# A change to a kernel

A Trainium2 kernel in raw Bass. Each change is traced through the code before it is run; then its result is given, and at the end why.

## The inputs

From the reference program:

~~~python
kernel_name = 'mk_conv_preact_d4_conv_nchw128_2e9b8b'
~~~

The reference program's inputs, by name, type and shape:

~~~text
x: float32 [1, 128, 96, 96]
L0_conv_qkv_w: float32 [384, 1, 3, 3]
L0_conv_qkv_b: float32 [384]
L0_conv_proj_w: float32 [128, 128, 1, 1]
L0_conv_proj_b: float32 [128]
L1_conv_conv_w: float32 [128, 128, 9]
L1_conv_gamma: float32 [128]
L1_conv_beta: float32 [128]
L1_conv_run_mean: float32 [128]
L1_conv_run_var: float32 [128]
L2_conv_weight: float32 [128, 128, 3, 3]
L2_conv_bias: float32 [128]
L3_conv_feat_s: float32 [8, 128, 32, 32]
L3_conv_w_atten: float32 [128, 128]
L3_conv_w_fsm: float32 [128, 128]
L3_conv_w_off: float32 [128, 256]
L3_conv_w_cm: float32 [216, 128, 3, 3]
L3_conv_b_cm: float32 [216]
L3_conv_w_dcn: float32 [128, 128, 3, 3]
L3_conv_b_dcn: float32 [128]
~~~

## The kernel

This version passes the check below. Parts that the changes do not touch are left out, as marked.

~~~python
from contextlib import ExitStack
import numpy as np
import concourse.bass as bass
from concourse import mybir
ALU = mybir.AluOpType
ACT = mybir.ActivationFunctionType
AX = mybir.AxisListType
F32 = mybir.dt.float32
BF16 = mybir.dt.bfloat16
C, H, W = 128, 96, 96
PIX = H * W
PW = W + 2
ROWS = 4
STEPS = H // ROWS
HEADS, HD, KS = 8, 16, 8
SUB = 48
QR, QC = 4, 8
# ... lines 18 to 24 stand in the diff
RP = W + 8
FH = 32
WA, WB = FH, 4
WSTEP = WB - 1
WINS = -(-(FH - 1) // WSTEP)
WK = WA * WB
FPW = WSTEP * WINS + 1
ROUND = 1.5 * 2 ** 23
DG, TAPS = 8, 9
SAMP = DG * TAPS
TILES = PIX // 128
CH = 6
PARTS = 8
# ... lines 38 to 41 left out
def attention_masks():
    row = np.full((C, TR, KR), 0.0, np.float32)
    col = np.full((C, TC, KC), 0.0, np.float32)
    for t in range(TR):
        for a in range(QR):
            start = min(max(QR * t + a - 3, 0), SUB - KS)
            for r in range(KR):
                if not start <= QR * t - PADK + r < start + KS:
                    row[a, t, r] = FAR
    for t in range(TC):
        for a in range(QC):
            start = min(max(QC * t + a - 3, 0), SUB - KS)
            for r in range(KC):
                if not start <= QC * t - 3 + r < start + KS:
# ... lines 56 to 62 left out
def shape_constants():
    p = np.arange(C)
    out = {}
    out["ident"] = np.eye(C, dtype=np.float32)
# ... lines 67 to 69 left out
    out["headq"] = (p[:, None] // HD == np.arange(HEADS)[None, :]).astype(np.float32) * HD ** -0.5
# ... lines 71 to 79 left out
CONSTS = ["ident", "gmean", "own3", "headq", "mrow", "mcol", "inrow", "incol", "basey", "basex", "iota"]
CWIDTH = dict(ident=C, gmean=C, own3=3 * C, headq=HEADS, mrow=TR * KR, mcol=TC * KC, inrow=C, incol=C,
# ... lines 82 to 84 left out
def build_program(nc, d, consts, out):
    with ExitStack() as ctx:
# ... lines 87 to 90 left out
        X = sb("X", [C, PIX])
        pad = sb("pad", [C, H * RP])
        work = sb("work", [C, 22000])
# ... lines 94 to 97 left out
        sqT = sb("sqT", [C, 5, C])
        Fwin = sb("Fwin", [WK, DG, WINS, CPG])
        cst = sb("cst", [C, sum(CWIDTH.values())])
        vec = sb("vec", [C, 12])
        mrow16 = sb("mrow16", [C, TR, KR], BF16)
        mcol16 = sb("mcol16", [C, TC, KC], BF16)
# ... lines 104 to 109 left out
        ps = ctx.enter_context(nc.psum_tensor("ps", [C, 8, 512], F32))
        off = 0
        con = {}
        for name in CONSTS:
            con[name] = cst[:, off:off + CWIDTH[name]]
            off += CWIDTH[name]
        ident = con["ident"]
# ... lines 117 to 120 left out
        at = 0
        for name, n in (("w1", 1152), ("w2", 1152), ("wd", 1152), ("cma", 1152), ("cmb", 1152), ("fsm", C),
                        ("att", C), ("off", 2 * C), ("proj", C), ("qkv", 3 * C * 9)):
            raw[name] = pad[:, at:at + n]
            at += n
        Q = work[:, 0:PIX]
        Qr = Q.rearrange("p (h w) -> p h w", w=W)
        kP = work[:, PIX:PIX + KPH * KPW].rearrange("p (h w) -> p h w", w=KPW)
        o2 = PIX + KPH * KPW
        vP = work[:, o2:o2 + KPH * KPW].rearrange("p (h w) -> p h w", w=KPW)
        o3 = o2 + KPH * KPW
        qkvT = work[:, o3:o3 + 9 * 3 * C].rearrange("p (t o) -> p t o", t=9)
        fs = work[:, 0:8 * FH * FH].rearrange("p (b n) -> p b n", b=8)
        Fpad = work[:, 8192:8192 + FH * FPW].rearrange("p (h w) -> p h w", w=FPW)
        wdr = work[:, 9600:9600 + 1152]
        Fcut = work[:, 10752:10752 + WINS * WK].rearrange("p (w k) -> p w k", w=WINS)
        Fmap = sb("Fmap", [C, FH * FH])
        ao = [0]
        def carve(n, base=pad):
            v = base[:, ao[0]:ao[0] + n]
# ... lines 141 to 155 stand in the diff
        cd = work[:, 5120:5120 + H * FH].rearrange("p (h w) -> p h w", w=FH)
        xg = [work[:, 8192 + 384 * i:8192 + 384 * (i + 1)] for i in range(2)]
        fa = [work[:, 8960 + 384 * i:8960 + 384 * (i + 1)] for i in range(2)]
        NS = TILES * SAMP
        UL, VL, MS, WI = (work[:, i * NS:(i + 1) * NS] for i in range(4))
        flat1 = w1T[:].rearrange("p a b -> p (a b)")
        flat2 = w2T[:].rearrange("p a b -> p (a b)")
        oms = [flat1[:, 384 * i:384 * (i + 1)] for i in range(2)]
        yx = flat2[:, 0:432].rearrange("p (a n) -> p a n", a=2)
        ee = flat2[:, 432:864].rearrange("p (a n) -> p a n", a=2)
        sg = flat1[:, 768:984]
        wja = work[:, 4 * NS:4 * NS + 216]
        uv = work[:, 4 * NS + 216:4 * NS + 648].rearrange("p (a n) -> p a n", a=2)
        ma = work[:, 4 * NS + 648:4 * NS + 864]
        ao[0] = 0
        HU = [carve(SAMP * WA).rearrange("p (s a) -> p s a", a=WA) for _ in range(2)]
        DV = carve(SAMP * WB)
        HV = [carve(SAMP * WB).rearrange("p (s a) -> p s a", a=WB) for _ in range(2)]
        PR = [carve(CH * WK) for _ in range(2)]
        PTS = [carve(384) for _ in range(4)]
        val0 = carve(SAMP * CPG)
        mst = carve(SAMP)
        orelu = carve(128)
        assert ao[0] <= H * RP
        val = [val0, work[:, 4 * NS:4 * NS + SAMP * CPG]]
        valT = flat1
        flatc = wcmT[:].rearrange("p a b -> p (a b)")
        GM = [flat2[:, 0:CH * WINS * CPG], flatc[:, 0:CH * WINS * CPG]]
        OH = flatc[:, CH * WINS * CPG:CH * WINS * CPG + SAMP * WINS]
# ... lines 185 to 197 stand in the diff
            for src, dst in (("w1", w1T), ("w2", w2T)):
                v = raw[src].rearrange("p (c t) -> p c t", t=9)
                for j in range(3):
                    jobs.append(([(v[:, :, 3 * j + i], 128 * i) for i in range(3)],
                                 dst[:, 3 * j:3 * j + 3, :].rearrange("p a b -> p (a b)"), C, 384))
            for j in range(3):
                jobs.append(([(wdr[:, 128 * (3 * j + i):128 * (3 * j + i + 1)], 128 * i) for i in range(3)],
                             wdT[:, 3 * j:3 * j + 3, :].rearrange("p a b -> p (a b)"), C, 384))
            va = raw["cma"].rearrange("p (c t) -> p c t", t=9)
            vb = raw["cmb"].rearrange("p (c t) -> p c t", t=9)
            for j in range(5):
                ts = [t for t in (2 * j, 2 * j + 1) if t < 9]
                src = []
                for n, t in enumerate(ts):
# ... lines 212 to 214 left out
            jobs.append(([(raw["proj"], 0), (raw["fsm"], 128), (raw["att"], 256)],
                         sqT[:, 0:3, :].rearrange("p a b -> p (a b)"), C, 384))
            jobs.append(([(ro[:, 0:C], 0), (ro[:, C:2 * C], 128)],
                         sqT[:, 3:5, :].rearrange("p a b -> p (a b)"), C, 256))
            for j in range(3):
                src = []
                ws = range(4 * j, min(4 * j + 4, WINS))
                for i, w in enumerate(ws):
                    src.append((Fcut[:, w, :], 128 * i))
                jobs.append((src, Fwin[:, :, ws[0]:ws[-1] + 1, :].rearrange("p g w c -> p w g c"), None,
                             128 * len(ws)))
            return jobs
        JOBS = weight_jobs()
        def first_job(t):
# ... lines 229 to 234 stand in the diff
                sp.sem_inc(S[n], 1)
            for h in range(4):
                sp.dma_start(X[:, 2304 * h:2304 * (h + 1)],
                             d["x"].rearrange("a c h w -> (a c) (h w)")[:, 2304 * h:2304 * (h + 1)]
                             ).then_inc(S["x_in"], 16)
            sp.dma_start(cst[:], consts).then_inc(S["c_in"], 16)
            sp.dma_start(fs, d["L3_conv_feat_s"].rearrange("b c h w -> c b (h w)")).then_inc(S["w_in"], 16)
            sp.dma_start(raw["qkv"], d["L0_conv_qkv_w"].rearrange("o a b c -> (o a b c)").partition_broadcast(C)
                         ).then_inc(S["w_in"], 16)
            sp.dma_start(raw["w1"], d["L1_conv_conv_w"].rearrange("o c t -> o (c t)")).then_inc(S["w_in"], 16)
            sp.dma_start(raw["w2"], d["L2_conv_weight"].rearrange("o c a b -> o (c a b)")).then_inc(S["w_in"], 16)
            sp.dma_start(raw["wd"], d["L3_conv_w_dcn"].rearrange("o c a b -> o (c a b)")).then_inc(S["w_in"], 16)
# ... lines 247 to 255 left out
            for i, n in enumerate(("L0_conv_proj_b", "L1_conv_gamma", "L1_conv_beta", "L1_conv_run_mean",
# ... lines 257 to 265 left out
        qb, kb, vb_ = vec[:, 0:1], vec[:, 1:2], vec[:, 2:3]
        pjb, gam, bet, rmean, rvar = (vec[:, i:i + 1] for i in range(3, 8))
        b2, bdc = vec[:, 8:9], vec[:, 9:10]
        T = lambda i, n=1: tiny[:, i:i + n]
        mv, t2, gm, nv, var, sd, rstd, nb = T(0, 2), T(2, 2), T(4, 2), T(6), T(7), T(8), T(9), T(10)
        s3, b3, gapn, att, att1 = T(11), T(12), T(13), T(14), T(15)
        lv, lsd, lrs, lsc, lsh = T(16), T(17), T(18), T(19), T(20)
        DVE_ROWS = 60
        @block.gpsimd
        def _(g):
            g.wait_ge(S["raw_done"], 1)
            nc.gpsimd.memset(kP, 0.0)
# ... lines 278 to 299 stand in the diff
                nc.gpsimd.tensor_copy(mst, MS[:, bass.ts(t, SAMP)])
                nc.gpsimd.tensor_tensor(
                    DV.rearrange("p (s a) -> p s a", a=WB),
                    VL[:, bass.ts(t, SAMP)].unsqueeze(2).broadcast_to([C, SAMP, WB]),
                    con["iota"][:, 0:WB].unsqueeze(1).broadcast_to([C, SAMP, WB]),
                    ALU.subtract).then_inc(S["dv_ready"], 1)
            def row_offsets(t, par, j):
                nc.gpsimd.tensor_tensor(
                    HU[par][:, PS * j:PS * j + PS, :],
                    UL[:, bass.ds(t * SAMP + PS * j, PS)].unsqueeze(2).broadcast_to([C, PS, WA]),
                    con["iota"].unsqueeze(1).broadcast_to([C, PS, WA]), ALU.subtract).then_inc(S["du_ready"], 1)
            def masked_hat(t, par):
                g.wait_ge(S["v_hat"], t + 1)
                nc.gpsimd.tensor_tensor(HV[par], DV.rearrange("p (s a) -> p s a", a=WB),
                                        mst.unsqueeze(2).broadcast_to([C, SAMP, WB]), ALU.mult)
            def add_out(t, job):
                g.drain()
                g.wait_ge(S["t_ev"], job)
                xw = X[:, bass.ts(t, 128)]
                nc.gpsimd.tensor_tensor(xw, xw, orelu, ALU.add).then_inc(S["x_out"], 1)
            def tile(t, par, first=False, last=False):
# ... lines 321 to 323 left out
                for c in range(CHUNKS):
# ... lines 325 to 328 left out
                    sl = slice(CH * c, CH * c + CH)
                    nc.gpsimd.tensor_tensor(
                        PR[c % 2].rearrange("p (s a b) -> p s a b", a=WA, b=WB),
                        HU[par][:, sl, :].unsqueeze(3).broadcast_to([C, CH, WA, WB]),
                        HV[par][:, sl, :].unsqueeze(2).broadcast_to([C, CH, WA, WB]),
                        ALU.mult).then_inc(S["pr_ready"], 1)
                    if c == 0 and not last:
                        column_offsets(t + 1)
                    if 1 <= c <= PARTS and not last:
                        row_offsets(t + 1, 1 - par, c - 1)
                    if c == 4 and not last:
                        masked_hat(t + 1, 1 - par)
# ... lines 341 to 347 left out
            with g.Fori(0, (TILES - 2) // 2) as pair:
# ... lines 349 to 354 left out
        def _(act):
# ... lines 356 to 358 left out
            def gn_apply(n, dst):
                act.wait_ge(S["gn_scale"], n + 1)
                nc.scalar.activation(dst[:, DVE_ROWS:H, :], Xr[:, DVE_ROWS:H, :], ACT.Identity, scale=rstd,
# ... lines 362 to 364 left out
            for n, (src, dst, m, width) in enumerate(JOBS):
                act.wait_ge(S["wt_ps"], n + 1)
                if m is None:
                    sv = ps[:, n % 4, 0:width].rearrange("p (w g c) -> p w g c", g=DG, c=CPG)
                    for w in range(width // 128):
                        i = nc.scalar.activation(dst[:, w], sv[:, w], ACT.Copy)
                    i.then_inc(S["wt_ev"], 1)
                else:
                    nc.scalar.activation(dst, ps[:, n % 4, 0:width], ACT.Copy).then_inc(S["wt_ev"], 1)
            gn_root(0)
            act.wait_ge(S["raw_done"], 1)
            gn_apply(0, padm[:, 1:H + 1, 1:W + 1])
            act.wait_ge(S["zeroed"], 1)
            for n in range(12):
                i, kv = n // 2, n % 2
                act.wait_ge(S["kv_ps"], n + 1)
# ... lines 381 to 409 stand in the diff
            gn_apply(2, padm[:, 1:H + 1, 1:W + 1])
            gn_root(3)
            act.wait_ge(S["att_ps"], 1)
            nc.scalar.activation(att, ps[:, 7, 0:1], ACT.Sigmoid).then_inc(S["att_sg"], 1)
            act.wait_ge(S["y_ps"], 1)
            for hh in range(2):
                i = nc.scalar.activation(ys[:, 16 * hh:16 * hh + 16, :].rearrange("p a b -> p (a b)"),
                                         ps[:, 5 + hh, :], ACT.Copy, scale=2.0)
            i.then_inc(S["y_ev"], 1)
            with act.Fori(0, STEPS // 2) as r:
                for i in range(2):
                    n = r * 2 + i
                    act.wait_ge(S["fx"], 1 + r * 2)
                    act.wait_ge(S["fa_ps"], n + 1)
                    nc.scalar.activation(fa[i], ps[:, i, 0:384], ACT.Copy).then_inc(S["fa_ev"], 1)
            with act.Fori(0, STEPS) as r:
# ... lines 426 to 429 left out
                i.then_inc(S["om_ev"], 1)
                act.wait_ge(S["coord"], 1 + r)
                act.wait_ge(S["omt_xy"], 1 + r + 1)
# ... lines 433 to 436 left out
                i.then_inc(S["om_sig"], 1)
# ... lines 438 to 445 left out
            def row_hats(t, par, j):
                act.wait_ge(S["du_ready"], t * PARTS + (j + 1))
                i = hat(HU[par][:, PS * j:PS * j + PS, :].rearrange("p s a -> p (s a)"))
                if j == PARTS - 1:
                    i.then_inc(S["u_hat"], 1)
            def evac(job, dst, src):
                act.wait_ge(S["t_ps"], job + 1)
                nc.scalar.activation(dst, src, ACT.Copy).then_inc(S["t_ev"], 1)
# ... lines 454 to 456 left out
            def out_job(t, job, bank):
                if not (isinstance(t, int) and t == 0):
# ... lines 459 to 461 left out
            def tile(t, par, first=False, last=False):
                job = first_job(t)
                k = 0
                for c in range(CHUNKS):
# ... lines 466 to 478 left out
                    if 3 <= c < 3 + PARTS and not last:
                        row_hats(t + 1, 1 - par, c - 3)
# ... lines 481 to 484 left out
            with act.Fori(0, (TILES - 2) // 2) as pair:
# ... lines 486 to 493 left out
        def _(pe):
            mm = nc.tensor.matmul
            def gn_mean(n):
                pe.wait_ge(S["gn_stats"], n + 1)
                mm(ps[:, 7, 0:2], con["gmean"], t2, start=True, stop=True).then_inc(S["gn_mean"], 1)
# ... lines 499 to 501 left out
            for n, (src, dst, m, width) in enumerate(JOBS):
                if n >= 4:
                    pe.wait_ge(S["wt_ev"], n - 3)
                for s, col in src:
                    k = s.shape[0]
                    i = nc.tensor.transpose(ps[:, n % 4, col:col + k], s, ident[0:k, 0:k])
# ... lines 508 to 511 left out
            with pe.Fori(0, STEPS // 4) as r:
                for i in range(4):
                    pe.wait_ge(S["cv_ev"], 1 + r * 4)
                    for t in range(9):
                        m = mm(ps[:, i, 0:384], qkvT[:, t, 0:C],
                               padm[:, bass.ds(r * 16 + (4 * i + t // 3), ROWS), t % 3:t % 3 + W],
                               start=(t == 0), stop=(t == 8))
                    m.then_inc(S["cv_ps"], 1)
            for n in range(12):
                i, kv = n // 2, n % 2
                if n >= 4:
                    pe.wait_ge(S["kv_ev"], n - 3)
                for t in range(9):
                    a, b = 16 * i + t // 3, t % 3
# ... lines 526 to 600 stand in the diff
            pe.wait_ge(S["l1diag"], 1)
            def message(k, bank, src):
                mm(ps[:, bank, 0:W], shiftd[:], ones[:], start=True, stop=False)
                pe.wait_ge(S["row_new"], k)
                for t in range(9):
                    m = mm(ps[:, bank, 0:W], w1T[:, t, :], rows[:, src, t:t + W], start=False, stop=(t == 8))
                m.then_inc(S["row_ps"], 1)
            message(0, 0, slice(0, 1))
            with pe.Fori(0, (H - 2) // 2) as pair:
                i = pair * 2 + 1
                message(i, 1, bass.ds(i, 1))
                message(i + 1, 0, bass.ds(i + 1, 1))
            message(H - 1, 1, slice(H - 1, H))
            with pe.Fori(0, (H - 2) // 2) as pair:
                i = pair * 2 + 1
                message(i + (H - 1), 0, bass.ds(i * -1 + (H - 1), 1))
                message(i + H, 1, bass.ds(i * -1 + (H - 2), 1))
# ... lines 618 to 620 left out
            with pe.Fori(0, STEPS // 4) as r:
                for i in range(4):
                    pe.wait_ge(S["c2_x"], 1 + r * 4)
                    for t in range(9):
                        m = mm(ps[:, i, 0:384], w2T[:, t, :],
                               padm[:, bass.ds(r * 16 + (4 * i + t // 3), ROWS), t % 3:t % 3 + W],
                               start=(t == 0), stop=(t == 8))
                    m.then_inc(S["c2_ps"], 1)
            for hh in range(2):
                m = mm(ps[:, 5 + hh, :], sqT[:, 4, :], Fmap[:, 512 * hh:512 * hh + 512], start=True, stop=True)
# ... lines 631 to 633 left out
            mm(ps[:, 7, 0:1], sqT[:, 2, :], gapn, start=True, stop=True).then_inc(S["att_ps"], 1)
            def arm(n, i):
                pe.wait_ge(S["xg_ready"], n + 1)
                mm(ps[:, i, 0:384], sqT[:, 1, :], xg[i], start=True, stop=True).then_inc(S["fa_ps"], 1)
            def off1(n, i):
                pe.wait_ge(S["fa_ev"], n + 1)
                mm(ps[:, 2 + i, 0:384], sqT[:, 3, :], fa[i], start=True, stop=True).then_inc(S["of_ps"], 1)
            arm(0, 0)
            with pe.Fori(0, (STEPS - 2) // 2) as pair:
# ... lines 643 to 651 left out
            with pe.Fori(0, STEPS) as r:
                pe.wait_ge(S["om_ev"], 1 + r)
                for hf in range(2):
                    for t in range(9):
                        m = mm(ps[0:108, hf, 0:384], wcmT[:, t, 108 * hf:108 * hf + 108],
                               padm[:, bass.ds(r * ROWS + t // 3, ROWS), t % 3:t % 3 + W],
                               start=(t == 0), stop=(t == 8))
                m.then_inc(S["om_ps"], 1)
                pe.wait_ge(S["om_sig"], 1 + r)
                pe.wait_ge(S["omt_xy"], 1 + r)
                pe.wait_ge(S["om_ev"], 1 + r + 1)
                for i in range(3):
                    for hf in range(2):
                        m = nc.tensor.transpose(
                            ps[:, 2 + i // 2, 256 * (i % 2) + 108 * hf:256 * (i % 2) + 108 * hf + 108],
                            oms[hf][0:108, 128 * i:128 * i + 128], ident[0:108, 0:108])
                m.then_inc(S["omt_ps"], 1)
            def turn(job, k, srcs, rows_out):
                if not (isinstance(job, int) and job + k < 2):
                    pe.wait_ge(S["t_ev"], job + (k - 1))
                for j, s in enumerate(srcs):
                    i = nc.tensor.transpose(ps[0:rows_out, 6 + k % 2, 128 * j:128 * j + 128], s, ident)
                return i
            def contract(n, c, jobs_done, between=None):
                if not (isinstance(n, int) and n < 2):
                    pe.wait_ge(S["g_used"], n - 1)
                pe.wait_ge(S["t_ev"], jobs_done)
                for j in range(CH):
# ... lines 680 to 682 left out
                    i = mm(ps[:, 3 * (c % 2) + j // 2, 256 * (j % 2):256 * (j % 2) + WINS * CPG],
# ... lines 684 to 686 left out
            def values_of(par, job, k, j):
                turn(job, k, [val[par][:, 128 * (3 * j + i):128 * (3 * j + i) + 128] for i in range(3)],
                     C).then_inc(S["t_ps"], 1)
            def output_of(job, k):
                pe.wait_ge(S["t_ev"], job + k)
                for j in range(9):
                    i = mm(ps[:, 6 + k % 2, 0:128], wdT[:, j, :], valT[:, 128 * j:128 * j + 128],
                           start=(j == 0), stop=(j == 8))
                i.then_inc(S["t_ps"], 1)
            def tile(t, par, first=False):
                job = first_job(t)
                k = 0
                for c in range(CHUNKS):
# ... lines 700 to 709 left out
                    else:
                        between = None
                        if 3 <= c < 6 and not first:
                            between = lambda: values_of(1 - par, job, k, c - 3)
# ... lines 714 to 720 left out
            with pe.Fori(0, (TILES - 2) // 2) as pair:
# ... lines 722 to 732 left out
        def _(v):
            V = nc.vector
            def gn_stats(n):
# ... lines 736 to 742 left out
                V.scalar_tensor_tensor(out=t2[:, 1:2], in0=mv[:, 0:1], scalar=mv[:, 0:1], in1=mv[:, 1:2],
                                       op0=ALU.mult, op1=ALU.add).then_inc(S["gn_stats"], 1)
# ... lines 745 to 747 left out
                V.scalar_tensor_tensor(out=nv, in0=gm[:, 0:1], scalar=gm[:, 0:1], in1=gm[:, 1:2],
                                       op0=ALU.mult, op1=ALU.subtract)
                v.drain()
                V.tensor_scalar(var, nv, -1.0, EPS, ALU.mult, ALU.add).then_inc(S["gn_var"], 1)
# ... lines 752 to 754 left out
                V.scalar_tensor_tensor(out=nb, in0=gm[:, 0:1], scalar=-1.0, in1=rstd, op0=ALU.mult,
                                       op1=ALU.mult).then_inc(S["gn_scale"], 1)
                v.drain()
            def gn_apply(dst):
                V.tensor_scalar(dst[:, 0:DVE_ROWS, :], Xr[:, 0:DVE_ROWS, :], rstd, nb, ALU.mult,
                                ALU.add).then_inc(S["gn_dve_apply"], 1)
# ... lines 761 to 769 left out
            V.tensor_scalar(lv, rvar, EPS, None, ALU.add).then_inc(S["l1c_var"], 1)
# ... lines 771 to 773 left out
            V.tensor_scalar(Fmap[:], fs[:, 0, :], BATCHW[0], None, ALU.mult)
            for b in range(1, 8):
                v.drain()
                V.scalar_tensor_tensor(out=Fmap[:], in0=fs[:, b, :], scalar=BATCHW[b], in1=Fmap[:],
                                       op0=ALU.mult, op1=ALU.add)
# ... lines 779 to 787 left out
            V.tensor_tensor(lsc, gam, lrs, ALU.mult)
            v.drain()
            V.tensor_scalar(raw["w1"], raw["w1"], lsc, None, ALU.mult).then_inc(S["wprep"], 1)
            V.scalar_tensor_tensor(out=lsh, in0=rmean, scalar=lsc, in1=bet, op0=ALU.mult, op1=ALU.subtract)
            v.drain()
            V.tensor_scalar(shiftd[:], ident, lsh, -1.0, ALU.mult, ALU.mult).then_inc(S["l1diag"], 1)
            for a, b in ((mrow16[:].rearrange("p a b -> p (a b)"), "mrow"),
                         (mcol16[:].rearrange("p a b -> p (a b)"), "mcol"), (inrow16[:], "inrow"),
                         (incol16[:], "incol")):
                V.tensor_copy(a, con[b])
            v.wait_ge(S["x_in"], 64)
            gn_stats(0)
            v.wait_ge(S["wt_ev"], len(JOBS))
            V.tensor_tensor(qkvT.rearrange("p t o -> p o t"), raw["qkv"].rearrange("p (o t) -> p o t", t=9),
                            con["own3"].unsqueeze(2).broadcast_to([C, 3 * C, 9]), ALU.mult)
            v.drain()
            zero_border()
            v.drain().then_inc(S["raw_done"], 1)
            gn_apply(padm[:, 1:H + 1, 1:W + 1])
            with v.Fori(0, STEPS // 4) as r:
                for i in range(4):
                    n = r * 4 + i
                    v.wait_ge(S["cv_ps"], n + 1)
                    V.tensor_scalar(Q[:, bass.ts(n, 384)], ps[:, i, 0:384], qb, None,
# ... lines 812 to 858 stand in the diff
            gn_apply(rows[:, :, 4:4 + W])
            v.drain()
            v.wait_ge(S["gn_apply"], 2)
            def add_row(k, bank, dst):
                v.wait_ge(S["row_ps"], k + 1)
                rw = rows[:, dst, 4:4 + W]
                V.scalar_tensor_tensor(out=rw, in0=ps[:, bank, 0:W].unsqueeze(1), scalar=0.0, in1=rw, op0=ALU.max,
                                       op1=ALU.add).then_inc(S["row_new"], 1)
            add_row(0, 0, slice(1, 2))
            with v.Fori(0, (H - 2) // 2) as pair:
                i = pair * 2 + 1
                add_row(i, 1, bass.ds(i + 1, 1))
                add_row(i + 1, 0, bass.ds(i + 2, 1))
            add_row(H - 1, 1, slice(H - 2, H - 1))
            with v.Fori(0, (H - 2) // 2) as pair:
                i = pair * 2 + 1
                add_row(i + (H - 1), 0, bass.ds(i * -1 + (H - 2), 1))
                add_row(i + H, 1, bass.ds(i * -1 + (H - 3), 1))
            v.drain()
            V.tensor_tensor(Xr, Xr, rows[:, :, 4:4 + W], ALU.add)
# ... lines 879 to 881 left out
            with v.Fori(0, STEPS // 4) as r:
                for i in range(4):
                    n = r * 4 + i
                    v.wait_ge(S["c2_ps"], n + 1)
                    xw = X[:, bass.ts(n, 384)]
                    V.scalar_tensor_tensor(out=xw, in0=ps[:, i, 0:384], scalar=b2, in1=xw, op0=ALU.add,
                                           op1=ALU.add).then_inc(S["c2_x"], 1)
            gn_stats(3)
            V.scalar_tensor_tensor(out=gapn, in0=mv[:, 0:1], scalar=rstd, in1=nb, op0=ALU.mult,
                                   op1=ALU.add).then_inc(S["gap_in"], 1)
            third = 1.0 / 3.0
            def upsample(src, diff, dst):
                V.tensor_tensor(diff[:, 0:FH - 1], src[:, 1:FH], src[:, 0:FH - 1], ALU.subtract)
                V.tensor_copy(dst[:, 1:3 * FH:3], src)
                V.tensor_copy(dst[:, 0:1], src[:, 0:1])
                V.tensor_copy(dst[:, 3 * FH - 1:3 * FH], src[:, FH - 1:FH])
                v.drain()
                for k in (1, 2):
                    V.scalar_tensor_tensor(out=dst[:, 1 + k:3 * FH - 1:3], in0=diff[:, 0:FH - 1],
                                           scalar=k * third, in1=src[:, 0:FH - 1], op0=ALU.mult, op1=ALU.add)
# ... lines 902 to 907 left out
            V.tensor_scalar(att1, att, 1.0, None, ALU.add)
            v.drain()
            V.tensor_tensor(s3, rstd, att1, ALU.mult)
            V.tensor_tensor(b3, nb, att1, ALU.mult)
            v.drain()
            def gated(n, i):
                V.tensor_scalar(xg[i], X[:, bass.ts(n, 384)], s3, b3, ALU.mult, ALU.add).then_inc(S["xg_ready"], 1)
            def add_arm(n, i):
                v.wait_ge(S["fa_ev"], n + 1)
                xw = X[:, bass.ts(n, 384)]
                V.tensor_tensor(xw, xw, fa[i], ALU.add)
                v.wait_ge(S["of_ps"], n + 1)
                m = padm[:, bass.ds(n * ROWS + 1, ROWS), 1:W + 1]
                V.tensor_tensor(m, ps[:, 2 + i, 0:384].rearrange("p (a b) -> p a b", b=W), m,
                                ALU.add).then_inc(S["of_ev"], 1)
                v.drain().then_inc(S["fx"], 1)
            gated(0, 0)
            gated(1, 1)
            with v.Fori(0, (STEPS - 2) // 2) as pair:
# ... lines 927 to 932 left out
            by = con["basey"].rearrange("p (i s) -> p i s", i=3)
            bx = con["basex"].rearrange("p (i s) -> p i s", i=3)
            with v.Fori(0, STEPS) as r:
                pt = ps[:, 2:4, :].rearrange("p b (i s) -> p (b i) s", i=2)[:, 0:3, :]
                v.wait_ge(S["omt_ps"], r + 1)
                V.tensor_tensor(yx[:, 0, :].rearrange("p (i s) -> p i s", i=3), pt[:, :, 0:SAMP], by, ALU.add)
                V.tensor_tensor(yx[:, 1, :].rearrange("p (i s) -> p i s", i=3), pt[:, :, SAMP:2 * SAMP], bx,
                                ALU.add)
                v.drain()
                V.tensor_scalar(con["basey"], con["basey"], float(ROWS), None, ALU.add)
                V.tensor_scalar(ee, yx, -47.5, None, ALU.add).then_inc(S["omt_xy"], 1)
                V.tensor_scalar(uv, yx, 1.0, float(H - 2), ALU.max, ALU.min)
                v.drain()
                V.tensor_scalar(uv, uv, 1.0, third, ALU.subtract, ALU.mult)
                v.drain()
                V.tensor_copy(UL[:, bass.ts(r, 216)], uv[:, 0, :])
                V.tensor_scalar(wja, uv[:, 1, :], third, -0.5, ALU.mult, ALU.add)
                v.drain()
                V.tensor_scalar(wja, wja, ROUND, None, ALU.add)
                v.drain()
                V.tensor_scalar(wja, wja, -ROUND, None, ALU.add)
                v.drain()
                V.scalar_tensor_tensor(out=VL[:, bass.ts(r, 216)], in0=wja, scalar=-float(WSTEP),
                                       in1=uv[:, 1, :], op0=ALU.mult, op1=ALU.add)
                V.tensor_copy(WI[:, bass.ts(r, 216)], wja)
                v.wait_ge(S["om_sig"], 1 + r + 1)
                v.wait_ge(S["om_abs"], r + 1)
                V.tensor_scalar(ee, ee, -1.0, 48.5, ALU.mult, ALU.add)
# ... lines 961 to 963 left out
                V.tensor_tensor(ma, sg, ee[:, 0, :], ALU.mult)
                v.drain()
                V.tensor_tensor(MS[:, bass.ts(r, 216)], ma, ee[:, 1, :], ALU.mult).then_inc(S["coord"], 1)
                v.drain()
            oh3 = OH.rearrange("p (s w) -> p s w", w=WINS)
            def window_sum(n, par, c):
                v.wait_ge(S["g_used"], n + 1)
                V.tensor_reduce(
                    val[par][:, CH * CPG * c:CH * CPG * (c + 1)].rearrange("p (s c) -> p s c", s=CH),
                    GM[c % 2].rearrange("p (s w c) -> p s c w", s=CH, w=WINS), AX.X,
                    ALU.add).then_inc(S["summed"], 1)
            def one_hot(t, half):
                k = SAMP // 2
                V.tensor_tensor(oh3[:, k * half:k * half + k, :],
                                WI[:, bass.ds(t * SAMP + k * half, k)].unsqueeze(2).broadcast_to([C, k, WINS]),
                                con["iota"][:, 0:WINS].unsqueeze(1).broadcast_to([C, k, WINS]),
                                ALU.is_equal).then_inc(S["onehot"], 1)
            def tile(t, par, first=False, last=False):
                for c in range(CHUNKS):
# ... lines 983 to 988 left out
                    V.tensor_tensor(
# ... lines 990 to 992 left out
                        oh3[:, CH * c:CH * c + CH, :].unsqueeze(3).broadcast_to([C, CH, WINS, CPG]),
                        ALU.mult).then_inc(S["g_used"], 1)
                    if c >= 1:
                        window_sum(n - 1, par, c - 1)
                    elif not first:
                        window_sum(n - 1, 1 - par, CHUNKS - 1)
# ... lines 999 to 1006 left out
            with v.Fori(0, (TILES - 2) // 2) as pair:
# ... lines 1008 to 1032 left out
~~~

## The check

Each version is built for the chip and then run in the instruction-level simulator with its race detector on. The run must end, and the outputs must be finite and agree with the reference within bounds. A version can fail by a data race, a semaphore race, a deadlock, NaN or inf, wrong values, a read of memory that it has not written, or a refusal by the build. The simulator fills memory that was never written with NaN and refuses most reads of bytes that still belong to an earlier tile. The race detector takes semaphore waits and drains, with what follows from them, as order. Queue order serves between TensorE's matmuls and transposes, except in the row-tile case below; on another engine it does not order a compute instruction's write after an earlier compute instruction's read, whatever the distance. It also counts as data races, when nothing orders them, two engines on one PSUM bank and 32-partition quadrant, reads included; two matmuls from different row tiles of one tiling mode into one bank and quadrant; and two Pool instructions in which different Q7 cores both read or both write the same 16 partitions, the cores being counted from each operand's start partition. A wait on an engine's compute instruction covers its earlier compute instructions. Most reads of SBUF or PSUM bytes last written under another tensor's name are refused, padding included.

## Change 1, to the kernel above

~~~diff
--- before.py
+++ after.py
@@ -18,7 +18,10 @@
 TR, TC = SUB // QR, SUB // QC
 KR, KC = QR + KS, QC + KS - 1
 KEYS = KR * KC
-KHALF = KEYS // 2
+KPAD = 192
+BLOCKS = HEADS * KPAD // 128
+VW = HD + 1
+TILES0 = TR * TC
 PADK = 4
 KPH, KPW = PADK + SUB + 4, 3 + SUB + 4
 FAR = -float(2 ** 99)
@@ -141,15 +144,16 @@
             ao[0] += n
             return v
         Qm = [carve(HEADS * 128).rearrange("p (h q) -> p h q", h=HEADS) for _ in range(2)]
-        vw = [carve(KEYS) for _ in range(2)]
-        Sx = [carve(HEADS * KEYS).rearrange("p (h k) -> p h k", h=HEADS) for _ in range(2)]
-        PT = [carve(512) for _ in range(4)]
-        vT = [carve(2 * HEADS * 17).rearrange("p (c h d) -> p c h d", c=2, h=HEADS) for _ in range(2)]
+        vw = [carve(KPAD) for _ in range(2)]
+        Sx = [carve(HEADS * KPAD).rearrange("p (h k) -> p h k", h=HEADS) for _ in range(2)]
+        PT = [carve(512) for _ in range(BLOCKS // 4)]
         On = carve(128)
         OT = carve(128)
         smax = carve(HEADS)
         srec = carve(HEADS)
         assert ao[0] <= H * RP
+        PAIR = 3 * VW * HEADS + 2 * VW
+        Vm = [work[:, o3 + HEADS // 2 * PAIR * i:o3 + HEADS // 2 * PAIR * (i + 1)] for i in range(2)]
         yr = work[:, 0:H * FH].rearrange("p (h w) -> p h w", w=FH)
         ys = work[:, 3072:3072 + FH * FH].rearrange("p (h w) -> p h w", w=FH)
         yd = work[:, 4096:4096 + FH * FH].rearrange("p (h w) -> p h w", w=FH)
@@ -185,13 +189,13 @@
         names = """x_in w_in c_in zeroed gn_stats gn_mean gn_var gn_sd gn_apply gn_dve_apply l1c_var l1c_sd
         raw_done wt_ps wt_ev wprep fmean l1diag
         cv_ps cv_ev kv_ps kv_ev
-        qm_ready s_ready vt_ps vt_ev s_sub p_ready pt_ps pt_act pt_dve o_ready o_norm ot_ps ot_ev pj_ps l0_x
+        vm_ready qm_ready s_ready vt_ps vt_ev s_sub p_ready pt_ps pt_ev o_ready o_norm ot_ps ot_ev pj_ps l0_x
         row_ps row_new
         c2_ps c2_x gap_in att_ps att_sg gn_scale y_ps y_ev y_up xg_ready fa_ps fa_ev of_ps of_ev fx
         om_ps om_ev omt_ps omt_xy om_sig om_abs coord
         pr_ready t_ps t_ev g_ready g_used onehot summed du_ready dv_ready u_hat v_hat x_out stored""".split()
         S = {n: sem(n) for n in names}
-        PRIMED = "vt_ps fx coord cv_ev vt_ev s_sub o_norm pt_dve l0_x c2_x om_ev om_sig omt_xy ot_ps".split()
+        PRIMED = "fx coord cv_ev c2_x om_ev om_sig omt_xy".split()
         block = ctx.enter_context(nc.Block())
         def weight_jobs():
             jobs = []
@@ -229,6 +233,18 @@
             return 0 if isinstance(t, int) and t == 0 else t * 28 - 4
         def chunk_job(c, first):
             return 2 * c + (0 if first else min(max(c - 3, 0), 4))
+        def slots(e, slot):
+            for tc in range(TC):
+                slot(0, tc, tc)
+            with e.Fori(1, TR) as tr:
+                for tc in range(TC):
+                    slot(tr, tc, tr * TC + tc)
+            slot(TR, 0, TILES0)
+            slot(TR, 1, TILES0 + 1)
+        def before(tr, tc, k):
+            return (tr, tc - k) if tc >= k else (tr - 1, tc - k + TC)
+        def there(n, k=0):
+            return not isinstance(n, int) or 0 <= n - k < TILES0
         @block.sync
         def _(sp):
             for n in PRIMED:
@@ -278,22 +294,26 @@
             nc.gpsimd.memset(vP, 0.0).then_inc(S["zeroed"], 1)
             g.wait_ge(S["kv_ev"], 12)
             g.wait_ge(S["cv_ev"], 1 + STEPS)
-            with g.Fori(0, TR) as tr:
-                for tc in range(TC):
-                    par = tc % 2
-                    n = tr * TC + tc
+            for b in range(2):
+                nc.gpsimd.memset(vw[b][:, KEYS:KPAD], 0.0)
+            def prepare(tr, tc, n):
+                if not there(n):
+                    return
+                par = tc % 2
+                if there(n, 2):
                     g.drain()
-                    g.wait_ge(S["vt_ps"], 1 + (n - 1 if tc >= 2 else tr * TC))
+                    g.wait_ge(S["vt_ps"], n - 1)
                     nc.gpsimd.tensor_tensor(T(40), T(41), T(41), ALU.mult)
-                    nc.gpsimd.tensor_copy(
-                        vw[par].rearrange("p (a b) -> p a b", b=KC),
-                        vP[:, bass.ds(tr * QR, KR), bass.ds(QC * tc, KC)])
-                    nc.gpsimd.tensor_tensor(
-                        Qm[par].rearrange("p h (a b) -> p h a b", b=16),
-                        Qr[:, bass.ds(tr * (2 * QR), 8), 16 * tc:16 * tc + 16].unsqueeze(1)
-                        .broadcast_to([C, HEADS, 8, 16]),
-                        con["headq"].unsqueeze(2).unsqueeze(3).broadcast_to([C, HEADS, 8, 16]),
-                        ALU.mult).then_inc(S["qm_ready"], 1)
+                nc.gpsimd.tensor_copy(
+                    vw[par][:, 0:KEYS].rearrange("p (a b) -> p a b", b=KC),
+                    vP[:, bass.ds(tr * QR, KR), bass.ds(QC * tc, KC)])
+                nc.gpsimd.tensor_tensor(
+                    Qm[par].rearrange("p h (a b) -> p h a b", b=16),
+                    Qr[:, bass.ds(tr * (2 * QR), 8), 16 * tc:16 * tc + 16].unsqueeze(1)
+                    .broadcast_to([C, HEADS, 8, 16]),
+                    con["headq"].unsqueeze(2).unsqueeze(3).broadcast_to([C, HEADS, 8, 16]),
+                    ALU.mult).then_inc(S["qm_ready"], 1)
+            slots(g, prepare)
             g.wait_ge(S["coord"], 1 + STEPS)
             def column_offsets(t):
                 g.drain()
@@ -381,29 +401,33 @@
                 nc.scalar.activation((kP, vP)[kv][:, PADK + 8 * i:PADK + 8 * i + 8, 3:3 + SUB],
                                      ps[:, 4 + n % 4, 0:384].rearrange("p (a b) -> p a b", b=SUB),
                                      ACT.Identity, bias=(kb, vb_)[kv]).then_inc(S["kv_ev"], 1)
-            with act.Fori(0, TR) as tr:
-                for tc in range(TC + 2):
-                    n = tr * TC + tc
-                    if tc < TC:
-                        par = tc % 2
-                        act.wait_ge(S["vt_ps"], 1 + n + 1)
-                        nc.scalar.activation(
-                            vT[par][0:KHALF, :, :, 0:HD],
-                            ps[0:KHALF, 6, 0:256].rearrange("p (c h d) -> p c h d", c=2, h=HEADS),
-                            ACT.Copy).then_inc(S["vt_ev"], 1)
-                    if tc >= 2:
-                        act.wait_ge(S["ot_ps"], 1 + n - 1)
-                        nc.scalar.activation(OT, ps[:, 7, 0:128], ACT.Copy).then_inc(S["ot_ev"], 1)
-                    if tc < TC:
-                        act.wait_ge(S["s_sub"], 1 + n + 1)
-                        nc.scalar.activation(Sx[par].rearrange("p h k -> p (h k)"),
-                                             Sx[par].rearrange("p h k -> p (h k)"),
-                                             ACT.Exp).then_inc(S["p_ready"], 1)
-                    if 1 <= tc <= TC:
-                        for j in (0, 2):
-                            act.wait_ge(S["pt_ps"], (n - 1) * 4 + j + 1)
-                            nc.scalar.activation(PT[j][0:KHALF, :], ps[0:KHALF, 4, 0:512],
-                                                 ACT.Copy).then_inc(S["pt_act"], 1)
+            def slot(tr, tc, n):
+                par = tc % 2
+                if there(n, 2):
+                    act.wait_ge(S["ot_ps"], n - 1)
+                    nc.scalar.activation(OT, ps[:, 7, 136:264], ACT.Copy).then_inc(S["ot_ev"], 1)
+                if there(n):
+                    act.wait_ge(S["vt_ps"], n + 1)
+                    tv = ps[:, 6, 0:384].rearrange("p (k m d) -> p k m d", k=3, m=HEADS // 2)
+                    vm = Vm[par].rearrange("p (m x) -> p m x", x=PAIR)
+                    B = VW * HEADS
+                    for dst, at, rows_, k, odd in ((slice(0, C), 0, slice(0, C), 0, 0),
+                                                   (slice(0, 64), B, slice(0, 64), 1, 0),
+                                                   (slice(64, C), B + VW, slice(0, 64), 0, 1),
+                                                   (slice(0, C), 2 * B + VW, slice(0, C), 2, 1)):
+                        i = nc.scalar.activation(vm[dst, :, at:at + HD],
+                                                 tv[rows_, k, :, HD * odd:HD * odd + HD], ACT.Copy)
+                    i.then_inc(S["vt_ev"], 1)
+                if there(n, 1):
+                    for j in range(BLOCKS // 4):
+                        act.wait_ge(S["pt_ps"], (n - 1) * (BLOCKS // 4) + j + 1)
+                        nc.scalar.activation(PT[j], ps[:, 4 + j % 2, 0:512], ACT.Copy).then_inc(S["pt_ev"], 1)
+                if there(n):
+                    act.wait_ge(S["s_sub"], n + 1)
+                    nc.scalar.activation(Sx[par][:, :, 0:KEYS], Sx[par][:, :, 0:KEYS],
+                                         ACT.Exp).then_inc(S["p_ready"], 1)
+            act.wait_ge(S["vm_ready"], 1)
+            slots(act, slot)
             gn_root(1)
             gn_apply(1, rows[:, :, 4:4 + W])
             gn_root(2)
@@ -526,75 +550,71 @@
                     m = mm(ps[:, 4 + n % 4, 0:384], qkvT[:, t, C * (1 + kv):C * (2 + kv)],
                            padm[:, a:a + 15:2, b:b + 95:2], start=(t == 0), stop=(t == 8))
                 m.then_inc(S["kv_ps"], 1)
-            def scores(tr, tc):
-                n = tr * TC + tc
-                par = tc % 2
-                pe.wait_ge(S["vt_ev"], 1 + n)
-                pe.wait_ge(S["qm_ready"], n + 1)
-                pe.wait_ge(S["s_sub"], 1 + n)
-                for h in range(HEADS):
+            def scores(tr, tc, heads):
+                for h in heads:
                     o = ps[:, h // 2, 256 * (h % 2):256 * (h % 2) + KEYS]
-                    mm(o, Qm[par][:, h, :], kP[:, bass.ds(tr * QR, KR), QC * tc:QC * tc + KC],
+                    mm(o, Qm[tc % 2][:, h, :], kP[:, bass.ds(tr * QR, KR), QC * tc:QC * tc + KC],
                        start=True, stop=False)
                     mm(o, inrow16[:], mrow16[:, bass.ds(tr, 1), :].rearrange("p a k -> p (a k)").unsqueeze(2)
                        .broadcast_to([C, KR, KC]), start=False, stop=False)
                     i = mm(o, incol16[:], mcol16[:, tc, :].unsqueeze(1).broadcast_to([C, KR, KC]),
                            start=False, stop=True)
-                i.then_inc(S["s_ready"], 1)
-                pe.wait_ge(S["o_norm"], 1 + (n - 1 if tc else n))
-                for c in range(2):
-                    i = nc.tensor.transpose(ps[0:KHALF, 6, 128 * c:128 * c + 128],
-                                            vw[par][:, KHALF * c:KHALF * c + KHALF], ident)
+                return i
+            def transpose_values(n, par):
+                if there(n, 1):
+                    pe.wait_ge(S["vt_ev"], n)
+                for k, (a, b) in enumerate(((0, 128), (128, KPAD), (64, KPAD))):
+                    i = nc.tensor.transpose(ps[0:b - a, 6, 128 * k:128 * k + 128], vw[par][:, a:b], ident)
                 i.then_inc(S["vt_ps"], 1)
-            def attend(tr, tc):
-                n = tr * TC + tc
-                par = tc % 2
-                O = ps[:, 6, 256:256 + 17 * HEADS].rearrange("p (h d) -> p h d", h=HEADS)
+            def attend(n, par):
+                J = BLOCKS // 4
                 def probs(j):
                     if j == 2:
-                        pe.wait_ge(S["pt_act"], n * 2 + 1)
-                    if j == 3:
-                        pe.wait_ge(S["pt_dve"], 1 + n * 2 + 1)
+                        pe.wait_ge(S["pt_ev"], n * J + 1)
                     for q in range(4):
-                        h, c = 2 * j + q // 2, q % 2
-                        i = nc.tensor.transpose(ps[0:KHALF, 4 + j % 2, 128 * q:128 * q + 128],
-                                                Sx[par][:, h, KHALF * c:KHALF * c + KHALF], ident)
+                        i = nc.tensor.transpose(ps[:, 4 + j % 2, 128 * q:128 * q + 128],
+                                                flat[:, 128 * (4 * j + q):128 * (4 * j + q + 1)], ident)
                     i.then_inc(S["pt_ps"], 1)
-                def values(j):
-                    pe.wait_ge(S["pt_dve" if j % 2 else "pt_act"], n * 2 + j // 2 + 1 + j % 2)
+                flat = Sx[par].rearrange("p h k -> p (h k)")
+                pe.wait_ge(S["p_ready"], n + 1)
+                if there(n, 1):
+                    pe.wait_ge(S["pt_ev"], n * J)
+                for j in range(J):
+                    probs(j)
+                if there(n, 1):
+                    pe.wait_ge(S["l0_x"], n)
+                pe.wait_ge(S["vt_ev"], n + 1)
+                for j in range(J):
+                    pe.wait_ge(S["pt_ev"], n * J + j + 1)
                     for q in range(4):
-                        h, c = 2 * j + q // 2, q % 2
-                        i = mm(O[:, h, :], PT[j][0:KHALF, 128 * q:128 * q + 128], vT[par][0:KHALF, c, h, :],
-                               start=(c == 0), stop=(c == 1))
-                    return i
-                pe.wait_ge(S["p_ready"], n + 1)
-                pe.wait_ge(S["pt_dve"], 1 + n * 2)
-                probs(0)
-                probs(1)
-                pe.wait_ge(S["vt_ev"], 1 + n + (2 if tc + 1 < TC else 1))
-                pe.wait_ge(S["o_norm"], 1 + n)
-                values(0)
-                probs(2)
-                values(1)
-                probs(3)
-                values(2)
-                values(3).then_inc(S["o_ready"], 1)
-            def project(tr, tc):
-                n = tr * TC + tc
-                pe.wait_ge(S["o_norm"], 1 + n + 1)
-                pe.wait_ge(S["l0_x"], 1 + n)
-                nc.tensor.transpose(ps[:, 7, 0:128], On, ident).then_inc(S["ot_ps"], 1)
-                pe.wait_ge(S["ot_ev"], n + 1)
-                mm(ps[:, 7, 128:256], sqT[:, 0, :], OT, start=True, stop=True).then_inc(S["pj_ps"], 1)
+                        b = 4 * j + q
+                        i = mm(ps[:, 7, 0:VW * HEADS], PT[j][:, 128 * q:128 * q + 128],
+                               block_values(par, b), start=(b == 0), stop=(b == BLOCKS - 1))
+                i.then_inc(S["o_ready"], 1)
+            def block_values(par, b):
+                at = PAIR * (b // 3) + VW * HEADS * (b % 3)
+                return Vm[par][:, at:at + VW * HEADS]
+            def slot(tr, tc, n):
+                par = tc % 2
+                if there(n):
+                    pe.wait_ge(S["qm_ready"], n + 1)
+                    if there(n, 1):
+                        pe.wait_ge(S["s_sub"], n)
+                    scores(tr, tc, range(HEADS // 2))
+                if there(n, 2):
+                    pe.wait_ge(S["o_norm"], n - 1)
+                    nc.tensor.transpose(ps[:, 7, 136:264], On, ident).then_inc(S["ot_ps"], 1)
+                if there(n):
+                    scores(tr, tc, range(HEADS // 2, HEADS)).then_inc(S["s_ready"], 1)
+                if there(n, 2):
+                    pe.wait_ge(S["ot_ev"], n - 1)
+                    mm(ps[:, 7, 264:392], sqT[:, 0, :], OT, start=True, stop=True).then_inc(S["pj_ps"], 1)
+                if there(n):
+                    transpose_values(n, par)
+                if there(n, 1):
+                    attend(n - 1, 1 - par)
             pe.wait_ge(S["kv_ev"], 12)
-            with pe.Fori(0, TR) as tr:
-                for tc in range(TC + 2):
-                    if tc < TC:
-                        scores(tr, tc)
-                    if tc >= 2:
-                        project(tr, tc - 2)
-                    if 1 <= tc <= TC:
-                        attend(tr, tc - 1)
+            slots(pe, slot)
             gn_mean(1)
             pe.wait_ge(S["gn_apply"], 2)
             pe.wait_ge(S["gn_dve_apply"], 2)
@@ -812,47 +832,45 @@
                                     ALU.add).then_inc(S["cv_ev"], 1)
             v.wait_ge(S["kv_ps"], 12)
             for b in range(2):
-                V.memset(vT[b][:, :, :, HD:HD + 1], 1.0)
-            v.drain()
+                V.memset(Sx[b][:, :, KEYS:KPAD], 0.0)
+                V.memset(Vm[b], 0.0)
+            v.drain()
+            for b in range(2):
+                vm = Vm[b].rearrange("p (m x) -> p m x", x=PAIR)
+                B = VW * HEADS
+                V.memset(vm[:, :, HD:HD + 1], 1.0)
+                V.memset(vm[0:64, :, B + HD:B + HD + 1], 1.0)
+                V.memset(vm[64:C, :, B + VW + HD:B + VW + HD + 1], 1.0)
+                V.memset(vm[:, :, 2 * B + VW + HD:2 * B + VW + HD + 1], 1.0)
+            v.drain().then_inc(S["vm_ready"], 1)
             def softmax_max(n, par):
                 sc = ps[:, 0:4, :].rearrange("p b (h k) -> p (b h) k", h=2)[:, :, 0:KEYS]
                 v.drain()
                 v.wait_ge(S["s_ready"], n + 1)
                 V.tensor_reduce(smax, sc, AX.X, ALU.max)
                 v.drain()
-                V.tensor_tensor(Sx[par], sc, smax.unsqueeze(2).broadcast_to([C, HEADS, KEYS]),
+                V.tensor_tensor(Sx[par][:, :, 0:KEYS], sc, smax.unsqueeze(2).broadcast_to([C, HEADS, KEYS]),
                                 ALU.subtract).then_inc(S["s_sub"], 1)
-            def evac_probs(n):
-                for j in (1, 3):
-                    v.wait_ge(S["pt_ps"], n * 4 + j + 1)
-                    V.tensor_scalar(PT[j][0:KHALF, :], ps[0:KHALF, 5, 0:512], 0.0, None,
-                                    ALU.add).then_inc(S["pt_dve"], 1)
             def normalise(n):
-                O = ps[:, 6, 256:256 + 17 * HEADS].rearrange("p (h d) -> p h d", h=HEADS)
+                O = ps[:, 7, 0:VW * HEADS].rearrange("p (h d) -> p h d", h=HEADS)
                 v.wait_ge(S["o_ready"], n + 1)
                 V.reciprocal(srec.unsqueeze(2), O[:, :, HD:HD + 1])
                 v.drain()
-                v.wait_ge(S["ot_ps"], 1 + n)
                 V.tensor_tensor(On.rearrange("p (h d) -> p h d", h=HEADS), O[:, :, 0:HD],
                                 srec.unsqueeze(2).broadcast_to([C, HEADS, HD]), ALU.mult).then_inc(S["o_norm"], 1)
-            def add_attention(tr, tc):
-                n = tr * TC + tc
+            def add_attention(tr, tc, n):
                 v.wait_ge(S["pj_ps"], n + 1)
                 xw = Xr[:, bass.ds(tr * 8, 8), 16 * tc:16 * tc + 16]
-                V.scalar_tensor_tensor(out=xw, in0=ps[:, 7, 128:256].rearrange("p (a b) -> p a b", b=16),
+                V.scalar_tensor_tensor(out=xw, in0=ps[:, 7, 264:392].rearrange("p (a b) -> p a b", b=16),
                                        scalar=pjb, in1=xw, op0=ALU.add, op1=ALU.add).then_inc(S["l0_x"], 1)
-            with v.Fori(0, TR) as tr:
-                for tc in range(TC + 2):
-                    n = tr * TC + tc
-                    if tc < TC:
-                        softmax_max(n, tc % 2)
-                    if 1 <= tc <= TC:
-                        if tc >= 2:
-                            add_attention(tr, tc - 2)
-                        evac_probs(n - 1)
-                        normalise(n - 1)
-                    if tc == TC + 1:
-                        add_attention(tr, tc - 2)
+            def slot(tr, tc, n):
+                if there(n, 2):
+                    add_attention(*before(tr, tc, 2), n - 2)
+                if there(n):
+                    softmax_max(n, tc % 2)
+                if there(n, 1):
+                    normalise(n - 1)
+            slots(v, slot)
             gn_stats(1)
             V.memset(rows[:, :, 0:4], 0.0)
             V.memset(rows[:, :, 4 + W:RP], 0.0)
~~~

### Trace

1. Hunks in order.
- Constants: `KHALF` goes. `KPAD`=192, `BLOCKS`=8*192/128=12, `VW`=17, `TILES0`=12*6=72. `KEYS`=12*15=180.
- Carving: `vw` and `Sx` widen to 192 keys per head, `PT` drops to 3 buffers, `vT` goes, `PAIR`=3*136+34=442, and `Vm` is two slices of `work` at `o3`.
- Semaphores: `vm_ready` and `pt_ev` are new, `pt_act`/`pt_dve` go, and PRIMED shrinks.
- Helpers: `slots`, `before`, `there`.
- Pool: pad memsets and `prepare`.
- ACT: `slot` copies bank 6 into `Vm`, banks 4/5 into `PT`, bank 7 into `OT`, and runs Exp on 180 keys.
- PE: split scores, three value transposes in bank 6, 12 probability blocks through banks 4/5, and O at bank 7 columns 0:136, with transpose 136:264 and projection 264:392.
- DVE: memsets of `Sx` padding and `Vm`, ones columns, and new slot order.

2. Space. In `pad`: 2048 + 384 + 3072 + 1536 + 256 + 16 = 7312, against H*RP = 96*104 = 9984. In `work`: KPH*KPW = 56*55 = 3080, so o3 = 9216+6160 = 15376. One `Vm` is 4*442 = 1768, so both end at 18912, below 22000. The highest bank 7 column is 392, below 512. All of it fits.

3. Do the new buffers overwrite live data? `Vm` covers `qkvT`, and `Sx` covers the padded image. DVE memsets both after `v.wait_ge(S["kv_ps"], 12)`, by which time PE has finished its last convolution. Pool's `vw` memset follows `kv_ev` 12, itself after `kv_ps`. ACT first writes `Vm` after `vm_ready`, posted on a drain after the memsets. Covered.

4. Slot loop. Slots 0..5 have integer n, the Fori covers tr=1..11 (n=6..71), then n=72 and 73. `there(72)` is false, while `there(72,1)` and `there(72,2)` hold; at 73 only `there(73,2)` holds. `before(12,0,2)` gives (11,4), tile 70, and `before(12,1,2)` gives (11,5), tile 71. TC is even, so `tc % 2` is the parity of n throughout.

5. Could the start deadlock now that primings are gone? Slot 0: PE needs `qm_ready` 1; Pool skips its wait for n<2. PE posts `s_ready` 1 and `vt_ps` 1. ACT posts `vt_ev` 1, then needs `s_sub` 1 from DVE, then posts `p_ready` 1. Slot 1: PE waits `s_sub` 1, `vt_ev` 1 and `p_ready` 1, all posted; `probs(2)` waits `pt_ev` 1, which ACT posts after `vt_ev` 2 and `pt_ps` 1. DVE takes `s_ready` 2, then `o_ready` 1. Slot 2: PE waits `o_norm` 1, posts `ot_ps` 1, waits `ot_ev` 1 (ACT's first act in slot 2), posts `pj_ps` 1; DVE begins with `pj_ps` 1 and posts `l0_x` 1, which attend(1) awaits. Progress continues. A middle trip, n=8: `o_norm` 7, `ot_ev` 7, `l0_x` 8-1=7 for attend(7): same pattern. Slot 73 has only tile 71's projection. No cycle appears.

6. Reuse. Banks 0-3: `scores(n)` waits `s_sub` n, so DVE has read tile n-1; tile 0 follows `cv_ev` through `qm_ready`. Bank 4: j=2 waits `pt_ev` 3n+1; the next tile waits `pt_ev` 3n+3 for everything. Bank 6: `vt_ev` n. `Vm[par]` for tile n is written after `vt_ps` n+1, after attend(n-2) on PE's in-order matmuls. `Sx[par]` is likewise behind `s_ready` n+1. `PT[j]` is rewritten after a `pt_ps` that follows the previous tile's matmuls. `vw` and `Qm` are rewritten after `vt_ps` n-1. `On` is rewritten after `o_ready`, later than the transpose reading it. Each pair has an ordering wait.

7. Bank 7 has three engines. PE transposes `On` after `o_norm`, ACT reads after `ot_ps`, PE projects after `ot_ev`, DVE reads after `pj_ps`, and attend waits `l0_x`. The flag `start=(b == 0)` clears the bank's bits, yet no other group is open there; the 12 matmuls run unbroken. The Trainium skill's PSUM page warns about two open groups in one bank and quadrant; there are not two.

8. New operands. ACT writes partitions 64:128 from PSUM partitions 0:64, both on quadrant starts. The transposes are 128, 64 and 128 wide, and the 64-wide one is read only over rows 0:64. The pad keys of `vw` are zero, and the `Sx` padding is 0 and excluded from Exp. Nothing unwritten is read.

9. Do block contents match their values? `flat` has 384 columns per head pair m, hence 3 blocks. Block 3m is head 2m keys 0..127. Block 3m+1 is head 2m keys 128..191 in rows 0:64 and head 2m+1 keys 0..63 in rows 64:128. Block 3m+2 is head 2m+1 keys 64..191. The ACT table (k=0 / k=1 / k=0 rows 0:64 / k=2) delivers exactly those keys. The keys agree.

10. Do the columns agree? O's layout is `"p (h d) -> p h d"` with head h at column 17h, so pair m's values must sit at offset 34m within the 136-wide operand. ACT writes pair m at absolute 442m + at, with at = 0, 136, 153, 289, since `vm` has `x=PAIR`. PE reads from `at = PAIR * (b // 3) + VW * HEADS * (b % 3)`, that is 442m + 136k. For b=3 (m=1, k=0) the read is 442:578 and the data is at 442:458, with the ones at 458: offset 0, head 0's columns, where 34 is required. For b=9 the read is 1326:1462, with data again at offset 0. The extra `2 * VW` in PAIR would move data by 34m only against blocks spaced 408 per pair; this reader advances 442, cancelling the shift.

11. What lies in columns 34:136 of each operand? Take k=2: the read is 442m+272 to 442m+408, and the writes are at +289..+305, offsets 17..33. For k=1, offsets 0..16 (rows 0:64) and 17..33 (rows 64:128). For k=0, offsets 0..16. The rest holds `V.memset(Vm[b], 0.0)`, and no write touches it. So heads 2..7 receive exactly 0 in all twelve matmuls, the sum column included, the probabilities being finite.

12. Consequence at tile 0: `V.reciprocal(srec.unsqueeze(2), O[:, :, HD:HD + 1])` takes 1/0 for heads 2..7, giving inf. The next multiply forms 0*inf = NaN in `On`; the transpose and projection carry it into X. Heads 0 and 1 also mix all pairs, but that is overtaken.

13. Weighing: no ordering fault, deadlock or illegal operand was found in the printed lines. The wrong stride in `block_values` is certain on every schedule and strikes in the first `normalise`. The forecast is non-finite values, inf in `srec` then NaN in `On`.

Verdict before the run: it produces NaN or inf (chance of passing: 2 in 100).

### Result

The version produced NaN or inf.

~~~text
NonfiniteError: pad has 12288 nonfinite elements, 75%
~~~

## Trying a fix

Steps 10 to 12 found it: `block_values` advances 442 columns per pair, so heads 2..7 get zero sums. The message's 12288 elements in `pad` fit six heads of 16 columns: 128 partitions by 6*16 columns, 75% of 128 by 128. The reader must advance 408, keeping the writers' 34m shift.

~~~diff
--- before.py
+++ after.py
@@ -593,5 +593,5 @@
                 i.then_inc(S["o_ready"], 1)
             def block_values(par, b):
-                at = PAIR * (b // 3) + VW * HEADS * (b % 3)
+                at = 3 * VW * HEADS * (b // 3) + VW * HEADS * (b % 3)
                 return Vm[par][:, at:at + VW * HEADS]
             def slot(tr, tc, n):
~~~

With reads at 408m+136k, pair m's data lands at offset 34m for its even head and 34m+17 for its odd head. For m up to 3, writes of neighbouring blocks fall outside each 136-column window, and the last read ends at 1632, below 1768. No wait or write changes. The remaining risk is a race or a value error in the later part of the attention that the NaN stopped from showing. Chance of passing: 90 in 100.

The patched version passed the check.

The pass confirms that reading at 408m+136k cures the fault and that no later error was hidden in the simulated run; the patched version was not run on a chip. It adds no order and gives up no overlap or part of the change. The other place to mend is the writers: with `block_values` left at 442m, both ACT's copies of the values and DVE's memsets of the ones columns would have to add 34m themselves. The message alone does not single out `On`: `srec`, read through `broadcast_to([C, HEADS, HD])`, gives the same count.

## Why change 1 failed

In a matmul, a value's column offset within the sliced moving operand selects its output column. O places head h at column 17h, so, with the same offsets written within every pair, the write stride of ACT's values and DVE's ones must exceed the slice stride by 34 columns per pair.

Before the change the output slice named the head: `O[:, h, :]` took `vT[par][0:KHALF, c, h, :]`, so no packing offset could misplace it. The rule is arithmetic in the code, on initialised and ordered data, so a chip would compute wrong attention too (not run).

The trace in hindsight. The forecast was right. Step 10 decided it, by comparing writer and reader addresses, and steps 11 and 12 carried it on to the non-finite values. The message bears out six non-finite heads, but does not show whether the run got as far as NaN in `On`. The patched version differs from the failing one only in `block_values`, so its pass, in the simulator, also supports the orders and layouts accepted in steps 2 to 9. The spread of NaN into X in step 12 was not run.

To carry over. When a packed matmul operand is sliced so that its offset selects output columns, compute writer and reader addresses for a block beyond the first group. A writer stride padded to create the shift must not be used again by the reader.
